# A change to a kernel

A Trainium2 kernel in raw Bass. Each change is traced through the code before it is run; then its result is given, and at the end why.

## The inputs

From the reference program:

~~~python
kernel_name = 'mk_decoder_preln_d1_seqx_r4_d7d0c3'
~~~

The reference program's inputs, by name, type and shape:

~~~text
x: float32 [16, 256, 256]
ctx_1024: float32 [16, 256, 256]
L0_attn_Wq: float32 [256, 256]
L0_attn_Wk: float32 [256, 256]
L0_attn_Wv: float32 [256, 256]
L0_attn_Wo: float32 [256, 256]
L0_attn_omega: float32 [128, 64]
L0_attn_W1: float32 [256, 1024]
L0_attn_b1: float32 [1024]
L0_attn_W2: float32 [1024, 256]
L0_attn_b2: float32 [256]
L0_attn_gamma: float32 [256]
L0_attn_beta: float32 [256]
L0_xattn_edge_index: int32 [2, 16]
L0_xattn_Wq: float32 [256, 256]
L0_xattn_bq: float32 [256]
L0_xattn_Wk: float32 [256, 256]
L0_xattn_bk: float32 [256]
L0_xattn_Wv: float32 [256, 256]
L0_xattn_bv: float32 [256]
L0_ffn_Wg: float32 [16, 256]
L0_ffn_W1: float32 [16, 256, 176]
L0_ffn_W2: float32 [16, 176, 256]
L0_ffn_W3: float32 [16, 256, 176]
~~~

## The kernel

This version passes the check below. Parts that the changes do not touch are left out, as marked.

~~~python
from contextlib import ExitStack
import concourse.bass as bass
from concourse import mybir
F32 = mybir.dt.float32
F32R = mybir.dt.float32r
I32 = mybir.dt.int32
BF16 = mybir.dt.bfloat16
ALU = mybir.AluOpType
ACT = mybir.ActivationFunctionType
AX_X = mybir.AxisListType.X
P = 128
LN_EPS = 1e-5
ATTN_LN_EPS = 1e6
FEAT_EPS = 1e-6
def decoder(nc, x, ctxT, WqT, WkT, Wv, Wo, omegaT, W1, b1, W2, b2, gamma, beta,
            xWqT, xbq, xWkT, xbk, xWvT, xbv, WgT, E1, E3, E2, out):
    NSEQ, S, D = x.shape
    DC = D // P
    TS = S // P
# ... lines 20 to 22 left out
    FF = W1.shape[1]
    FC = FF // P
    NE = WgT.shape[1]
    INTER = E1.shape[2]
    IR = INTER - P
# ... lines 28 to 32 left out
    PHI_SCALE = float(M) ** -0.5
    PROJ_SCALE = float(DH) ** -0.25
    V1W = DH + 1
    ATW = S + P
# ... lines 37 to 60 left out
    with ExitStack() as stack:
# ... lines 62 to 66 left out
        b1_sb = sb("b1_sb", [P, FC])
# ... lines 68 to 77 left out
        before = sb("before", [P, P])
# ... lines 79 to 129 left out
        X = sb1("X", [P, NT, D])
        wq, wk = (cut(pair(n, DC * H * M), "p (c n) -> p c n", c=DC) for n in ("wq", "wk"))
        wv, wo = (cut(pair(n, DC * D), "p (c n) -> p c n", c=DC) for n in ("wv", "wo"))
        phi = sb1("phi", [P, 4, H, M])
        qpT = sb1("qpT", [P, H, S])
        kpT = sb1("kpT", [P, H, S])
        xnT, attnT = (cut(pair(n, DC * S), "p (c s) -> p c s", c=DC) for n in ("xnT", "attnT"))
        attn_cols = 2 * (2 * DC * H * M + 2 * DC * D) + 4 * H * M + 2 * H * S + 4 * DC * S
        up_cols = NE * 2 * INTER
        assert 2 * up_cols <= attn_cols
        w1 = cut(pair("w1", DC * FF), "p (c n) -> p c n", c=DC)
        hT = cut(pair("hT", DC * S), "p (c s) -> p c s", c=DC)
        w2 = cut(pair("w2", FC * D), "p (c n) -> p c n", c=FC)
        hidden_cols = 2 * (DC * FF + DC * S)
# ... lines 144 to 149 left out
        fT = cut(pair("fT", FC * S), "p (f s) -> p f s", f=FC)
        part_raw = sb1("part_raw", [P, UP + 2 * D])
        part_rest_hi = sb1("part_rest_hi", [P, D], F32R)
        xwv = cut(pair("xwv", DC * D), "p (c n) -> p c n", c=DC)
        y = sb1("y", [P, TS, D])[:, :, :]
        attn = y
        freed_cols += 2 * FC * S + UP + 3 * D + 2 * DC * D + TS * D
# ... lines 157 to 159 left out
        xn2T, qT, v2, prT, ctx = (cut(pair(n, DC * S), "p (c s) -> p c s", c=DC) for n in (
            "xn2T", "qT", "v2", "prT", "ctx"))
        freed_cols += 2 * DC * S
        xwq = cut(pair("xwq", DC * D), "p (c n) -> p c n", c=DC)
        xn2, pr, ctx_raw = (sb1(n, [P, TS, D])[:, :, :] for n in ("xn2", "pr", "ctx_raw"))
# ... lines 165 to 171 left out
        relu_v1 = sb1("relu_v1", [P, 4 * S + TS * H * V1W])
        relu = relu_v1[:, 0:4 * S].rearrange("p (a b s) -> p a b s", a=2, b=2)
        v1 = relu_v1[:, 4 * S:].rearrange("p (t h d) -> p t h d", t=TS, h=H)
        assert TS * TOPK * RW <= 4 * S + TS * H * V1W
# ... lines 176 to 209 left out
        ps = stack.enter_context(nc.psum_tensor("ps", [P, 8, 512], F32))
# ... lines 211 to 222 left out
        xnT_hi, attnT_hi, hT_hi, xn2T_hi, qT_hi, v2_hi, prT_hi, ctx_hi = (sem(f"{n}_hi_ready") for n in (
            "xnT", "attnT", "hT", "xn2T", "qT", "v2", "prT", "ctx"))
# ... lines 225 to 231 left out
        xn_ready, z_ready, xn2_ready, xn3_ready = sem("xn_ready"), sem("z_ready"), sem("xn2_ready"), sem("xn3_ready")
# ... lines 233 to 239 left out
        attnT_ps, attnT_ready = sem("attnT_ps"), sem("attnT_ready")
        wo_ps, y_ready = sem("wo_ps"), sem("y_ready")
        zT_ps, hT_ready = sem("zT_ps"), sem("hT_ready")
        w1_ps, relu_ready, fT_ready = sem("w1_ps"), sem("relu_ready"), sem("fT_ready")
        w2_ps, xb2_ready, x1_ready = sem("w2_ps"), sem("xb2_ready"), sem("x1_ready")
        xn2T_ps, xn2T_ready = sem("xn2T_ps"), sem("xn2T_ready")
        q_ps, qT_ready = sem("q_ps"), sem("qT_ready")
        score_ps, snmax_ready, pr_ready, rsum_ready = (sem(n) for n in (
            "score_ps", "snmax_ready", "pr_ready", "rsum_ready"))
        v2_ps, v2_ready, prT_ps, prT_ready = sem("v2_ps"), sem("v2_ready"), sem("prT_ps"), sem("prT_ready")
        av_ps, xbv_ready, x2_ready = sem("av_ps"), sem("xbv_ready"), sem("x2_ready")
# ... lines 251 to 255 left out
        (zeroed, oh_ready, rank_ps, counts_ready, hot_used, place_ready, placed,
         gap_ready, egap_ready, row_ready, expert_ps, plan_ready) = (sem(n) for n in (
             "zeroed", "oh_ready", "rank_ps", "counts_ready", "hot_used",
# ... lines 259 to 277 left out
        def hold(eng, s, value):
            eng.wait_ge(s, value)
# ... lines 280 to 318 left out
        def split_hi_of(p):
            hi = X[:, bass.ds(p[2], 4), :].rearrange("p t d -> p (t d)").bitcast(F32R)
            rest = part_rest_hi[0:IR, :] if p[3] is None else X[0:IR, p[2] + 4, :].bitcast(F32R)
            return hi[:, UP:UP + D], hi[:, 0:UP], rest
        block = stack.enter_context(nc.Block())
        @block.sync
        def _(sp):
# ... lines 326 to 339 left out
            load(b1_sb[:, :], b1, ffn_loaded)
# ... lines 341 to 384 left out
            def turn(i, a, f, b, r, nxt):
                last_ffn = isinstance(i, int) and i == NSEQ
# ... lines 387 to 451 left out
        def _(pool):
# ... lines 453 to 464 left out
            for lo in (0, S):
# ... lines 466 to 483 left out
            def root(n, seq, eps):
                pool.wait_ge(mv_ready[n], seq + 1)
                pool.tensor_tensor(veps[:, n, :], mv[:, n, :, 1], eps[:, :], ALU.add).then_inc(veps_ready[n], 1)
                pool.wait_ge(veps_ready[n], seq + 1)
                pool.tensor_tensor(rstd[:, n, :], veps[:, n, :], halfneg[:, :], ALU.pow).then_inc(rstd_ready[n], 1)
            def add_bias(seq, row, after, done):
                hold(pool, after, seq + 1)
                xs = X[:, tiles_of(seq), :]
                pool.tensor_tensor(xs, xs, row[:, :].unsqueeze(1).broadcast_to([P, TS, D]), ALU.add).then_inc(done, 1)
            def split_ctx(seq):
                hold(pool, ctx_loaded, (seq + 1) * 16)
                pool.tensor_copy(ctx[0], ctx_raw).then_inc(ctx_hi, 1)
                hold(pool, ctx_hi, seq + 1)
                pool.tensor_tensor(ctx[1], ctx_raw, ctx[0].bitcast(F32), ALU.subtract).then_inc(ctx_ready, 1)
# ... lines 498 to 503 left out
            def place_rows(r):
                step = [0]
                def then(ins):
                    step[0] += 1
                    ins.then_inc(ranked, 1)
                    pool.wait_ge(ranked, r * RANK_STEPS + step[0])
                pool.wait_ge(counts_ready, r + 1)
                then(pool.tensor_tensor(carry[:, 1, :], carry[:, 0, :], counts[:, TS, :], ALU.add))
                then(pool.tensor_tensor(upto[:, :, :], carry[:, :, :], counts[:, 0:TS, :], ALU.add))
                then(pool.tensor_tensor(carry[:, 0, :], carry[:, 1, :], counts[:, TS + 1, :], ALU.add))
# ... lines 514 to 518 left out
                while n > 1:
                    n //= 2
                    then(pool.tensor_tensor(sums[:, :, :, 0:n], sums[:, :, :, 0:n], sums[:, :, :, n:2 * n], ALU.add))
# ... lines 522 to 545 left out
            def turn(i, a, f, b, r, nxt):
# ... lines 547 to 552 left out
                if first(i):
                    for c in range(2):
                        half = slice(c * FC // 2, (c + 1) * FC // 2)
                        pool.wait_ge(split_hi, N_ATTN_SPLIT + 2 + (c + 1))
                        pool.tensor_tensor(w2[1][:, half, :], raw_w2[:, half, :], w2[0][:, half, :].bitcast(F32),
                                           ALU.subtract).then_inc(pool_split_lo, 1)
                    pool.wait_ge(split_hi, N_ATTN_SPLIT + 5)
                    pool.tensor_tensor(xwv[1], raw_xv[:, :, :], xwv[0].bitcast(F32), ALU.subtract)\
# ... lines 561 to 569 left out
                last_ffn = isinstance(i, int) and i == NSEQ
                last_cross = isinstance(i, int) and i == NSEQ + 1
                last_turn = isinstance(i, int) and i == NSEQ + 2
                if b is not None and not last_cross:
                    add_bias(b, bv_sb, xn2_ready, xbv_ready)
                    if last_ffn:
                        load_experts_up()
                    if not (isinstance(b, int) and b == NSEQ - 1):
                        hold(pool, v2_ps, b + 1)
                        pool.wait_ge(score_ps, b + 1)
# ... lines 580 to 584 left out
                if r is not None and not last_ffn and not buffer_of(r):
# ... lines 586 to 590 left out
                if b is not None and not last_ffn:
                    root(3, b, eps_ln)
                if r is not None and not last_ffn:
# ... lines 594 to 596 left out
                if last_ffn:
# ... lines 598 to 600 left out
                if last_ffn:
# ... lines 602 to 606 left out
            def load_experts_up():
                pool.wait_ge(parts_kept, NE * 6 * 16 + 16)
                pool.wait_ge(wo_ps, NSEQ)
# ... lines 610 to 612 left out
                pool.wait_ge(w1_ps, NSEQ * 4)
# ... lines 614 to 618 left out
            def load_experts_last():
                pool.wait_ge(score_ps, NSEQ)
# ... lines 621 to 632 left out
            def scatter(s, u):
# ... lines 634 to 636 left out
                pool.indirect_dma_start(out_rows, bass.IndirectOffsetOnAxis(sidx[:, u:u + 1], 0), yg[:, u, :], None,
                                        bounds_check=NT * P - 1, oob_is_err=False, compute_op=ALU.add).then_inc(scattered[u], 16)
            in_groups(lambda s, u, last: scatter(s, u), pool)
        @block.tensor
        def _(pe):
            def mm(out_, lhsT, rhs, start=True, stop=True):
                return pe.matmul(out_, lhsT, rhs, start=start, stop=stop)
            def keep_clock(bank, n):
                for _ in range(n):
                    mm(ps[:, bank, 0:S], ident[:, :], mask[:, 0:S])
            def turn_tiles(bank, src):
                for c in range(DC):
                    for t in range(TS):
                        lo = c * S + t * P
                        last = pe.transpose(ps[:, bank, lo:lo + P], src[:, t, c * P:(c + 1) * P], ident[:, :])
                return last
            def mm3(out_, lhsT, rhs, at_l, at_r, start, stop):
                mm(out_, lhsT[0][at_l], rhs[0][at_r], start, False)
                mm(out_, lhsT[0][at_l], rhs[1][at_r], False, False)
# ... lines 656 to 666 stand in the diff
                    for c in range(DC):
                        last = mm3(ps[:, bank, e * S:(e + 1) * S], w, srcT, cols(c, e * P, P), cols(c, 0, S),
                                   c == 0, c == DC - 1)
                return last
            def fuse(n):
                for c in range(DC):
                    for h in range(H):
                        lo = n * H * D + h * D + c * P
                        last = mm(ps[:, 2 * n + c, h * M:(h + 1) * M], raw_wT[:, lo:lo + P], raw_wT[:, 2 * H * D:])
                    last.then_inc(fused_ps, 1)
            def beta_w1(lo, hi):
                for ff in range(lo, hi):
                    for c in range(DC):
                        last = mm(ps[:, 4, ff:ff + 1], raw_w1[:, c, ff * P:(ff + 1) * P], bet_sb[:, c:c + 1],
# ... lines 681 to 690 left out
            def score_weights():
                pe.wait_ge(cross_w_ready, 3)
                for c in range(DC):
                    for e in range(DC):
                        mm(ps[:, 6, c * D:(c + 1) * D], nat_q[:, e, c * P:(c + 1) * P], nat_k[:, e, :],
                           e == 0, e == DC - 1)
                for c in range(DC):
                    for e in range(DC):
                        mm(ps[:, 7, D + c:D + c + 1], nat_k[:, e, c * P:(c + 1) * P], bq_sb[:, e:e + 1],
                           e == 0, e == DC - 1)
                for t in range(TS):
                    for e in range(DC):
                        mm(ps[:, 7, D + DC + t:D + DC + t + 1], bk_rows[:, e, :], bq_sb[:, e:e + 1],
                           e == 0, e == DC - 1)
                for e in range(DC):
                    last = mm(ps[:, 7, 0:D], bk_rows[:, e, :], nat_q[:, e, :], e == 0, e == DC - 1)
# ... lines 707 to 713 left out
            def router(b, bank):
                pe.wait_ge(xn3T_ready, b + 1)
                for t in range(TS):
                    for c in range(DC):
                        last = mm(ps[:, bank, t * NE:(t + 1) * NE], xn3T[:, c, t * P:(t + 1) * P], wg_sb[:, c, :],
                                  c == 0, c == DC - 1)
                last.then_inc(logit_ps, 1)
            def turn(i, a, f, b, r, nxt):
                last_ffn = isinstance(i, int) and i == NSEQ
                last_cross = isinstance(i, int) and i == NSEQ + 1
                def project(g, w):
                    t = g % TS
                    for c in range(DC):
                        last = mm3(ps[:, g, :], xnT, w, cols(c, t * P, P), cols(c, 0, H * M), c == 0, c == DC - 1)
# ... lines 728 to 736 stand in the diff
                        pe.wait_ge(split_lo, 4)
                    pe.wait_ge(xnT_ready, a + 1)
                    by_token(5, xnT, wv).then_inc(v_ps, 1)
# ... lines 740 to 754 stand in the diff
                    project(1, wq)
                if last_ffn:
                    keep_clock(0, 2)
                if f is not None:
                    pe.wait_ge(z_ready, f + 1)
                    turn_tiles(4, y).then_inc(zT_ps, 1)
                if last_cross:
                    turn_router_rows(b - 1, 0)
                if b is not None:
                    pe.wait_ge(xn2T_ready, b + 1)
                    by_feature(6, xn2T, xwq).then_inc(q_ps, 1)
                if last_cross:
                    router(b - 1, 1)
                if f is not None:
# ... lines 769 to 788 stand in the diff
                    pe.wait_ge(oh_ready, r + 1)
                    oh_rows = oh[:, :, :].rearrange("p t e -> p (t e)")
                    mm(ps[:, 5, 0:TS * NE], before_01[:, :], oh_rows)
                    mm(ps[:, 5, TS * NE:2 * TS * NE], ones_01[:, :], oh_rows).then_inc(rank_ps, 1)
                if f is not None:
                    if a is not None:
                        pe.wait_ge(phi_ready, a * 4 + 2)
                    ffn_in(2, 0)
                if f is not None:
                    ffn_in(3, 1)
                if a is not None:
                    if f is not None:
                        pe.wait_ge(relu_ready, f * 4 + 2)
                    if first(a):
                        pe.wait_ge(split_lo, N_ATTN_SPLIT)
                    project(2, wk)
                    project(3, wk)
                if isinstance(i, int) and i == NSEQ + 2:
# ... lines 807 to 814 stand in the diff
                                   ff == 0, ff == FC - 1)
                    return last
                if f is not None:
                    pe.wait_ge(fT_ready, f * 4 + 2)
                    ffn_out(0, 0, FC // 2)
                if last_cross:
                    keep_clock(2, 5)
                if b is not None:
                    pe.wait_ge(pr_ready, b + 1)
                    turn_tiles(7, pr).then_inc(prT_ps, 1)
                if f is not None:
                    pe.wait_ge(fT_ready, f * 4 + 4)
                    ffn_out(0, FC // 2, FC)
                if last_ffn:
                    ffn_out(1, 0, FC).then_inc(w2_ps, 1)
                    count_choices()
                def turn_phi(g0, done):
                    pe.wait_ge(phi_ready, a * 4 + (g0 + 2))
                    for h in range(H):
                        for t in range(TS):
                            last = pe.transpose(ps[:, g0 + h // 2, h % 2 * S + t * P:h % 2 * S + (t + 1) * P],
                                                phi[:, g0 + t, h, :], ident[:, :])
                        if h % 2:
                            last.then_inc(done, 1)
                if a is not None:
                    turn_phi(0, qpT_ps)
                    turn_phi(2, kpT_ps)
                if f is not None and not last_ffn:
                    ffn_out(1, 0, 2)
# ... lines 844 to 852 stand in the diff
                    pe.wait_ge(qpT_ready, a + 1)
                    pe.wait_ge(kpT_ready, a + 1)
                    for h in range(H):
                        mm(ps[:, h, 0:S], kpT[:, h, 0:P], qpT[:, h, :])
                        mm(ps[:, h, S:ATW], kpT[:, h, P:S], qpT[:, h, P:S]).then_inc(aT_ps, 1)
                if f is not None and not last_ffn:
                    ffn_out(1, 2, FC // 2)
                if a is not None:
                    pe.wait_ge(v1_ready, a + 1)
                    for h in range(H):
                        pe.wait_ge(aT_ready, a * 4 + (h + 1 if h > 1 else 2))
                        col = slice(h * V1W, (h + 1) * V1W)
                        mm(ps[:, 0, col], aT[:, h, 0:P], v1[:, 0, h, :])
                        mm(ps[:, 1, col], aT[:, h, P:S], v1[:, 0, h, :], True, False)
                        last = mm(ps[:, 1, col], aT[:, h, S:ATW], v1[:, 1, h, :], False, True)
# ... lines 868 to 871 left out
                if f is not None and not last_ffn:
                    ffn_out(1, FC // 2, FC - 2)
                if last_cross:
                    keep_clock(2, 7)
                if b is not None and not last_ffn:
                    turn_router_rows(b, 7)
                if last_cross:
                    keep_clock(2, 1)
                if first(i):
                    turn_cross_weights()
                    beta_w1(4, FC).then_inc(b1_ps, 1)
                if nxt is not None:
                    if r is not None:
                        pe.wait_ge(counts_ready, r + 1)
                    turn_next(nxt)
                if a is not None:
                    pe.wait_ge(attn_ready, a + 1)
                    turn_tiles(2, attn).then_inc(attnT_ps, 1)
                if f is not None and not last_ffn:
                    ffn_out(1, FC - 2, FC).then_inc(w2_ps, 1)
# ... lines 892 to 899 stand in the diff
            pe.wait_ge(const_ready, N_CONST)
            fuse(0)
            turn_next(0)
            fuse(1)
            in_turns(pe, turn)
            keep_clock(2, 9)
            pe.wait_ge(row_ready, 1)
            mm(ps[0:1, 1, 0:P], expert_of_tile[:, :], ident[:, :])
            mm(ps[0:1, 1, P:2 * P], row_g[:, :], ident[:, :]).then_inc(expert_ps, 1)
            pe.wait_ge(em_loaded, 16 * 4)
            pe.wait_ge(plan_ready, 1)
            expert_at = {}
            def expert_of(s, u, keep):
                e = expert_at.pop(u, None)
                if e is None:
                    e = nc.values_load_multi_w_load_instructions(
                        expert_i[0:1, bass.ds(s, 1)], engines=[mybir.EngineType.PE], min_val=0, max_val=NE - 1,
                        skip_runtime_bounds_check_because="VectorE limits the expert numbers to 0..NE-1")[1][0]
# ... lines 918 to 925 left out
            def up(s, u):
                e = expert_of(s, u, True)
                def part(x_part, w, c, start, stop):
                    return mm(ps[:, 2 + u % 2, 0:2 * INTER], xgT[x_part][:, u % 2, c, :],
# ... lines 930 to 944 left out
            def down(s, u):
# ... lines 946 to 949 left out
                def part(hid_part, c, w, rows, start, stop):
                    return mm(ps[:, 6 + u % 2, 0:D], hidT[hid_part][0:rows, u % 2, c, :],
# ... lines 952 to 958 left out
            keep_clock(2, 10)
# ... lines 960 to 962 left out
            def slot_tiles(s, u, last):
                if isinstance(s, int) and s == 1:
                    pe.wait_ge(edges_loaded, 16 * 2)
                    for o in range(2):
                        last_mm = mm(ps[0:1, 1, (2 + o) * P:(3 + o) * P], edge[:, o, D:D + 1], ident[:, :])
# ... lines 968 to 982 left out
        def _(act):
            def copy(out_, in_):
                return act.activation(out_, in_, ACT.Copy)
            def bank(n):
                return ps[:, n, :].rearrange("p (a b) -> p a b", a=2)
# ... lines 988 to 996 left out
            for w, raw in ((wv, raw_v), (wo, raw_o)):
# ... lines 998 to 1002 left out
            for c in range(DC):
                act.activation(w1[0][:, c, :], raw_w1[:, c, :], ACT.Copy, scale=gam_sb[:, c:c + 1])\
# ... lines 1005 to 1008 left out
            def copy_router_rows(b, bank_no):
                act.wait_ge(xn3T_ps, b + 1)
                copy(xn3T, bank(bank_no)).then_inc(xn3T_ready, 1)
            def turn(i, a, f, b, r, nxt):
                last_ffn = isinstance(i, int) and i == NSEQ
# ... lines 1014 to 1030 left out
                def features(g):
                    act.wait_ge(nmax_ready, a * 4 + (g + 1))
                    for h in range(H):
                        last = act.activation(phi[:, g, h, :], ps[:, g, h * M:(h + 1) * M], ACT.Exp,
                                              bias=nmax[:, g, h:h + 1])
                    last.then_inc(phi_ready, 1)
                def hidden(g, bank_no):
                    act.wait_ge(w1_ps, f * 4 + (g + 1))
                    if g >= 2:
                        act.wait_ge(fT_ready, f * 4 + (g - 1))
                    elif not first(f):
# ... lines 1042 to 1053 stand in the diff
                if b is not None:
                    if not last_ffn:
                        values(b, 7)
                if last_cross:
                    copy_router_rows(b - 1, 0)
                if f is not None:
                    act.wait_ge(zT_ps, f + 1)
                    copy(hT[0], bank(4)).then_inc(hT_hi, 1)
                if a is not None:
                    features(0)
                if b is not None:
                    act.wait_ge(q_ps, b + 1)
                    for c in range(DC):
                        last = act.activation(qT[0][:, c, :], bank(6)[:, c, :], ACT.Identity, bias=bg_sb[:, c:c + 1])
                    last.then_inc(qT_hi, 1)
# ... lines 1069 to 1072 left out
                if first(i):
                    act.wait_ge(cross_loaded, 16 * 7)
                    copy(xwv[0], raw_xv[:, :, :]).then_inc(split_hi, 1)
                if f is not None:
# ... lines 1077 to 1080 left out
                    hidden(0, 2)
                    hidden(1, 3)
                if b is not None:
                    act.wait_ge(snmax_ready, b + 1)
                    for t in range(TS):
                        last = act.activation(pr[:, t, :], bank(7)[:, t, :], ACT.Exp, bias=snmax[:, t:t + 1],
                                              accum_out=ssum[:, t:t + 1])
                    last.then_inc(pr_ready, 1)
                def choice_counts(seq):
                    act.wait_ge(gap_ready, seq + 1)
                    act.activation(egap[:, :], gap[:, :], ACT.Exp).then_inc(egap_ready, 1)
                    if last_cross or last_turn:
                        return
                    if not first(seq):
                        act.wait_ge(hot_used, seq)
                    act.wait_ge(rank_ps, seq + 1)
                    copy(counts[:, :, :].rearrange("p n e -> p (n e)"), ps[:, 5, 0:2 * TS * NE])\
                        .then_inc(counts_ready, 1)
# ... lines 1099 to 1105 stand in the diff
                    if f is not None:
                        hidden(3, 1)
                if a is not None:
                    features(2)
                if a is not None:
                    features(3)
                if i_first_split:
                    round_part(splits_of(i)[0])
                if r is not None and not last_ffn and not last_cross and not last_turn:
                    choice_counts(r)
                if b is not None:
                    act.wait_ge(prT_ps, b + 1)
                    copy(prT[0], bank(7)).then_inc(prT_hi, 1)
                if last_ffn or last_cross:
                    choice_counts(r)
                if a is not None:
                    for n in range(2):
                        act.wait_ge(qpT_ps, a * 2 + (n + 1))
                        last = act.activation(qpT[:, 2 * n:2 * n + 2, :], bank(n), ACT.Identity,
                                              bias=feat_eps[:, 0:1], scale=PHI_SCALE)
# ... lines 1126 to 1128 left out
                if b is not None and not last_ffn:
# ... lines 1130 to 1132 left out
                if a is not None:
                    act.wait_ge(attnT_ps, a + 1)
                    copy(attnT[0], bank(2)).then_inc(attnT_hi, 1)
# ... lines 1136 to 1152 left out
            def tile_of(s):
                return nc.values_load_multi_w_load_instructions(
                    tile_i[0:1, bass.ds(s, 1)], engines=[mybir.EngineType.Activation], min_val=0, max_val=ROW_TILES - 1,
                    skip_runtime_bounds_check_because="VectorE limits the tile numbers to 0..ROW_TILES-1")[1][0]
# ... lines 1157 to 1198 left out
        def _(dve):
            def bank(n):
                return ps[:, n, :].rearrange("p (a b) -> p a b", a=2)
            def x_tile(seq, t):
                return X[:, bass.ds(seq * TS + t, 1), :].rearrange("p t d -> p (t d)")
# ... lines 1204 to 1211 left out
            def ln_apply(n, seq, src, dst, done):
                dve.wait_ge(mv_ready[n], seq + 1)
                dve.wait_ge(rstd_ready[n], seq + 1)
                for t in range(TS):
                    last = dve.tensor_scalar(dst[:, t, :], src(t), mv[:, n, t, 0:1], rstd[:, n, t:t + 1],
                                             ALU.subtract, ALU.mult)
                last.then_inc(done, 1)
            def rest(dst, whole, hi, waits, value, done):
                dve.wait_ge(waits, value)
                dve.tensor_tensor(dst, whole, hi.bitcast(F32), ALU.subtract).then_inc(done, 1)
            def rest_biased(dst, whole, bias, hi, waits, value, done):
                dve.wait_ge(waits, value)
                for c in range(DC):
                    last = dve.scalar_tensor_tensor(dst[:, c, :], whole[:, c, :], bias[:, c:c + 1],
                                                    hi[:, c, :].bitcast(F32), ALU.add, ALU.subtract)
# ... lines 1227 to 1229 left out
            ln_stats(0, 0, lambda t: x_tile(0, t))
            ln_apply(0, 0, lambda t: x_tile(0, t), xn_next, xn_ready)
            def rest_next(a):
                rest(xnT[1], bank(5), xnT[0], xnT_hi, a + 1, xnT_ready)
            def rest_fused(n, w):
                for c in range(DC):
                    dve.wait_ge(split_hi, 2 + 2 * n + c + 1)
                    dve.scalar_tensor_tensor(w[1][:, c, :], ps[:, 2 * n + c, :], PROJ_SCALE,
                                             w[0][:, c, :].bitcast(F32), ALU.mult, ALU.subtract).then_inc(split_lo, 1)
            for n, (w, raw) in enumerate(((wv, raw_v), (wo, raw_o))):
                rest(w[1], raw[:, :, :], w[0], split_hi, n + 1, split_lo)
# ... lines 1241 to 1243 left out
            for c in range(DC):
                dve.wait_ge(split_hi, N_ATTN_SPLIT + (c + 1))
                dve.scalar_tensor_tensor(w1[1][:, c, :], raw_w1[:, c, :], gam_sb[:, c:c + 1],
                                         w1[0][:, c, :].bitcast(F32), ALU.mult, ALU.subtract).then_inc(split_lo, 1)
            def part_rest(p, n):
                raw, hi = split_raw(p)[n], split_hi_of(p)[n]
                hold(dve, part_hi_ready, p[1] * 3 + (n + 1))
                dve.tensor_tensor(raw.bitcast(F32R), raw, hi.bitcast(F32), ALU.subtract).then_inc(part_lo_ready, 1)
# ... lines 1252 to 1267 left out
            def gates(r):
                step = [r * 2]
                def then(ins):
                    step[0] += 1
                    ins.then_inc(gated, 1)
                    dve.wait_ge(gated, step[0])
                then(dve.tensor_scalar(gden[:, :], egap[:, :], 1.0, None, ALU.add))
# ... lines 1275 to 1277 left out
                then(dve.reciprocal(kept[:, :, 0, D + 1], gden[:, :]))
# ... lines 1279 to 1281 left out
            def then(ins):
                steps[0] += 1
                ins.then_inc(routed, 1)
                dve.wait_ge(routed, steps[0])
            def place_own(r):
# ... lines 1287 to 1289 left out
                then(dve.tensor_tensor(carry[:, 1, :], carry[:, 0, :], ranks[:, TS, :], ALU.add))
                then(dve.tensor_tensor(upto[:, :, :], carry[:, :, :], ranks[:, 0:TS, :], ALU.add))
                then(dve.tensor_tensor(sums[:, :, :, :], hot[:, :, :, :],
                                       upto[:, :, :].unsqueeze(1).broadcast_to([P, TOPK, TS, NE]), ALU.mult))
                then(dve.tensor_reduce(place_f[:, :, :], sums[:, :, :, :], AX_X, ALU.add))
                dve.tensor_copy(place_i[:, buffer_of(r), :, :], place_f[:, :, :]).then_inc(place_ready, 1)
                then(dve.tensor_tensor(carry[:, 0, :], carry[:, 1, :], ranks[:, TS + 1, :], ALU.add))
            def logits_in(b, bank_no):
                hold(dve, logit_ps, b + 1)
                dve.tensor_copy(logits[:, :, :], ps[:, bank_no, 0:TS * NE].rearrange("p (t e) -> p t e", e=NE))\
                    .then_inc(logit_ready, 1)
            def first_sum(f):
                dve.wait_ge(w2_ps, f + 1)
                dve.wait_ge(xb2_ready, f + 1)
                xs = X[:, tiles_of(f), :]
                dve.tensor_tensor(xs, bank(4), xs, ALU.add).then_inc(x1_ready, 1)
                hold(dve, x1_ready, f + 1)
                ln_stats(2, f, lambda t: x_tile(f, t))
            def turn(i, a, f, b, r, nxt):
                last_ffn = isinstance(i, int) and i == NSEQ
                last_cross = isinstance(i, int) and i == NSEQ + 1
                def row_max(g):
                    dve.wait_ge(proj_ps, a * 4 + (g + 1))
                    dve.tensor_reduce(nmax[:, g, :], ps[:, g, :].rearrange("p (h m) -> p h m", h=H), AX_X, ALU.max,
# ... lines 1314 to 1322 stand in the diff
                    rest(xn2T[1], bank(6), xn2T[0], xn2T_hi, b + 1, xn2T_ready)
                if b is not None:
                    if not last_ffn:
                        rest(v2[1], bank(7), v2[0], v2_hi, b + 1, v2_ready)
                if f is not None:
                    rest(hT[1], bank(4), hT[0], hT_hi, f + 1, hT_ready)
                if a is not None:
                    row_max(1)
                if last_cross:
                    dve.wait_ge(xn2_ready, b + 1)
                    dve.tensor_tensor(X[:, tiles_of(b), :], X[:, tiles_of(b), :],
                                      bv_sb[:, :].unsqueeze(1).broadcast_to([P, TS, D]), ALU.add).then_inc(xbv_ready, 1)
# ... lines 1335 to 1338 left out
                if b is not None:
                    rest_biased(qT[1], bank(6), bg_sb, qT[0], qT_hi, b + 1, qT_ready)
# ... lines 1341 to 1345 left out
                if f is not None:
                    hidden(0)
                if b is not None:
                    dve.wait_ge(xn2_ready, b + 1)
                    for t in range(TS):
                        last = dve.scalar_tensor_tensor(xrow_full[:, t, :], xn2[:, t, :], 1.0, wrow[:, :],
# ... lines 1352 to 1354 left out
                    dve.tensor_tensor(row_bias[:, :], xrow[:, :], brow_sb[:, :], ALU.add).then_inc(shifted, 1)
                    dve.wait_ge(shifted, b * 4 + 2)
                    dve.wait_ge(score_ps, b + 1)
                    dve.tensor_reduce(smax[:, :], bank(7), AX_X, ALU.max, negate=True).then_inc(shifted, 1)
                    dve.wait_ge(shifted, b * 4 + 3)
                    dve.tensor_tensor(row_max_of[:, :], smax[:, :], row_bias[:, :], ALU.subtract).then_inc(shifted, 1)
                    dve.wait_ge(shifted, b * 4 + 4)
                    dve.tensor_tensor(snmax[:, :], row_max_of[:, :], row_bias[:, :], ALU.add).then_inc(snmax_ready, 1)
                    if last_cross:
                        logits_in(b - 1, 1)
                        first_choice()
# ... lines 1366 to 1371 stand in the diff
                    rest(prT[1], bank(7), prT[0], prT_hi, b + 1, prT_ready)
                if r is not None:
                    hold(dve, chosen, (r + 1) * CHOICE_STEPS)
                    dve.tensor_tensor(oh[:, :, :], hot[:, 0], hot[:, 1], ALU.add).then_inc(oh_ready, 1)
                    if not first(r):
# ... lines 1377 to 1384 stand in the diff
                    if a is not None:
                        row_max(g)
                for p in splits_of(i)[0:1]:
                    for n in range(0 if i_first_split else 1, 3):
                        part_rest(p, n)
                if r is not None and not last_cross:
                    dve.wait_ge(egap_ready, r + 1)
                    gates(r)
                if first(i):
                    dve.wait_ge(cross_loaded, 16 * 7)
# ... lines 1395 to 1397 left out
                if b is not None:
                    if not last_cross:
                        rest(prT[1], bank(7), prT[0], prT_hi, b + 1, prT_ready)
# ... lines 1401 to 1405 left out
                if a is not None:
                    for n in range(2):
                        dve.wait_ge(kpT_ps, a * 2 + (n + 1))
                        last = dve.tensor_scalar(kpT[:, 2 * n:2 * n + 2, :], bank(2 + n), PHI_SCALE, FEAT_EPS,
                                                 ALU.mult, ALU.add)
                    last.then_inc(kpT_ready, 1)
                if nxt is not None:
                    hold(dve, x_loaded, (nxt + 1) * 16)
                    ln_stats(0, nxt, lambda t: x_tile(nxt, t))
                if last_ffn:
                    first_sum(f)
                if b is not None:
                    dve.wait_ge(av_ps, b + 1)
                    dve.wait_ge(xbv_ready, b + 1)
                    dve.wait_ge(rsum_ready, b + 1)
                    for t in range(TS):
                        last = dve.scalar_tensor_tensor(x_tile(b, t), bank(6)[:, t, :], rsum[:, t:t + 1], x_tile(b, t),
                                                        ALU.mult, ALU.add)
                    last.then_inc(x2_ready, 1)
                if a is not None:
# ... lines 1426 to 1431 stand in the diff
                if last_cross:
                    place_own(r)
# ... lines 1434 to 1441 stand in the diff
                if b is not None:
                    if not first(b):
                        dve.wait_ge(rows_kept, b)
                    ln_apply(3, b, lambda t: x_tile(b, t), xn3, xn3_ready)
                if a is not None:
                    num = ps[:, 0:TS, 0:H * V1W].rearrange("p t (h d) -> p t h d", h=H)
                    dve.wait_ge(num_ps, a + 1)
                    dve.tensor_scalar(den[:, :, :], num[:, :, :, DH], FEAT_EPS, None, ALU.add).then_inc(den_ready, 1)
                    dve.wait_ge(den_ready, a + 1)
                    dve.reciprocal(rden[:, :, :], den[:, :, :]).then_inc(rden_ready, 1)
# ... lines 1452 to 1455 left out
                    rest(attnT[1], bank(2), attnT[0], attnT_hi, a + 1, attnT_ready)
                if nxt is not None:
                    rest_next(nxt)
                if f is not None and not last_ffn:
                    first_sum(f)
                if b is not None and not last_ffn:
                    logits_in(b, 6)
                if a is not None:
                    dve.wait_ge(wo_ps, a + 1)
                    dve.wait_ge(xn_kept, a + 1)
                    dve.tensor_tensor(y, bank(3), xn, ALU.add).then_inc(y_ready, 1)
                    hold(dve, y_ready, a + 1)
                    ln_stats(1, a, lambda t: y[:, t, :])
                if f is not None and not last_ffn:
                    ln_apply(2, f, lambda t: x_tile(f, t), xn2, xn2_ready)
                if first(i):
                    dve.wait_ge(b1_ps, 1)
                    dve.tensor_tensor(b1_sb[:, :], ps[:, 4, 0:FC], b1_sb[:, :], ALU.add).then_inc(b1_ready, 1)
# ... lines 1474 to 1477 left out
                    dve.scalar_tensor_tensor(xwq[1], bank(6), SCORE_SCALE, xwq[0].bitcast(F32),
                                             ALU.mult, ALU.subtract).then_inc(split_lo, 1)
            in_turns(dve, turn)
            place_own(NSEQ - 1)
            then(dve.tensor_tensor(total[:, :], carry[:, 0, :], place0[:, :], ALU.subtract))
            then(dve.tensor_scalar(need_i[:, :], total[:, :], float(P - 1), None, ALU.add))
            then(dve.tensor_scalar(need_s[:, :], need_i[:, :], 7, None, ALU.logical_shift_right))
            then(dve.tensor_copy(need[:, :], need_s[:, :]))
            cum, cbufs, n = need, (cum_a, cum_b), 1
            while n < NE:
# ... lines 1488 to 1490 left out
                then(dve.tensor_tensor(dst[:, n:], cum[:, n:], cum[:, 0:NE - n], ALU.add))
                cum, n = dst, 2 * n
            then(dve.tensor_scalar(ended[:, :], cum[:, :], part_no[:, :], None, ALU.is_le))
            dve.tensor_tensor(ended_need[:, :], ended[:, :], need[:, :], ALU.mult)
            then(dve.tensor_reduce(expert_of_tile[:, :], ended[:, :], AX_X, ALU.add))
            then(dve.tensor_reduce(first_tile[:, :], ended_need[:, :], AX_X, ALU.add))
            then(dve.tensor_tensor(row_f[:, :], part_no[:, :], first_tile[:, :], ALU.subtract))
            dve.scalar_tensor_tensor(row_g[:, :], expert_of_tile[:, :], float(NT), row_f[:, :], ALU.mult, ALU.add)\
                .then_inc(row_ready, 1)
            dve.wait_ge(row_ready, 1)
            then(dve.tensor_scalar(row_c[:, :], row_g[:, :], float(ROW_TILES - 1), float(P), ALU.min, ALU.mult))
            dve.tensor_copy(edge_i[:, 0:1], row_c[:, :])
            dve.tensor_scalar(edge_i[:, 1:2], row_c[:, :], float(P - 1), None, ALU.add).then_inc(row_ready, 1)
# ... lines 1504 to 1511 left out
            for n in range(2):
                last = dve.tensor_scalar(late_need[:, n:n + 1], real[:, SURE:SURE + 1], 16.0, float(16 * (SURE // GB + n)),
                                         ALU.mult, ALU.add)
            then(last)
# ... lines 1516 to 1521 left out
            def meeting_tiles():
                for k in range(1, ADDING):
                    last = dve.tensor_tensor(meeting[:, k - 1, k:], lasts[:, k:], firsts[:, 0:SLOT_TILES - k], ALU.is_ge)
                then(last)
# ... lines 1526 to 1528 left out
                then(last)
            def numbers_of_tiles():
                for k in range(1, ADDING):
                    last = dve.scalar_tensor_tensor(added_need[:, k - 1, k:], meeting[:, k - 1, k:], 16.0,
                                                    round_of[:, 0:SLOT_TILES - k], ALU.mult, ALU.add)
                last.then_inc(ranges_ready, 1)
            def rows_in(s, u):
                dve.wait_ge(xgT_hi, s + 1)
                dve.tensor_tensor(xgT[1][:, u % 2], ps[:, u % 2, 0:D].rearrange("p (c s) -> p c s", c=DC),
                                  xgT[0][:, u % 2].bitcast(F32), ALU.subtract).then_inc(xgT_ready, 1)
# ... lines 1539 to 1544 left out
            def hidden_in(s, u):
                dve.wait_ge(hidT_hi, s + 1)
                dve.tensor_tensor(hidT[1][:, u % 2], ps[:, 4 + u % 2, 0:2 * P].rearrange("p (c s) -> p c s", c=2),
                                  hidT[0][:, u % 2].bitcast(F32), ALU.subtract).then_inc(hidT_ready, 1)
            def scatter_index(s, u):
                if not (isinstance(s, int) and s < GB):
                    hold(dve, scattered[u], (s - u) * PER + 16)
                dve.tensor_scalar(sidx[:, u:u + 1], xg[:, u, D:D + 1], float(NT * P), None, ALU.add)\
# ... lines 1553 to 1609 left out
~~~

## The check

Each version is built for the chip and then run in the instruction-level simulator with its race detector on. The run must end, and the outputs must be finite and agree with the reference within bounds. A version can fail by a data race, a semaphore race, a deadlock, NaN or inf, wrong values, a read of memory that it has not written, or a refusal by the build. The simulator fills memory that was never written with NaN and refuses most reads of bytes that still belong to an earlier tile.

## Change 1, to the kernel above

~~~diff
--- before.py
+++ after.py
@@ -656,11 +656,17 @@
                 return mm(out_, lhsT[1][at_l], rhs[0][at_r], False, stop)
             def cols(c, lo, n):
                 return (slice(None), c, slice(lo, lo + n))
-            def by_token(bank, srcT, w):
+            def by_token(bank, srcT, w, rest_ready=None, value=None):
                 for t in range(TS):
+                    to = ps[:, bank, t * D:(t + 1) * D]
                     for c in range(DC):
-                        last = mm3(ps[:, bank, t * D:(t + 1) * D], srcT, w, cols(c, t * P, P), cols(c, 0, D),
-                                   c == 0, c == DC - 1)
+                        at_l, at_r = cols(c, t * P, P), cols(c, 0, D)
+                        mm(to, srcT[0][at_l], w[0][at_r], c == 0, False)
+                        mm(to, srcT[0][at_l], w[1][at_r], False, False)
+                    if t == 0 and rest_ready is not None:
+                        pe.wait_ge(rest_ready, value)
+                    for c in range(DC):
+                        last = mm(to, srcT[1][cols(c, t * P, P)], w[0][cols(c, 0, D)], False, c == DC - 1)
                 return last
             def by_feature(bank, srcT, w):
                 for e in range(DC):
@@ -728,9 +734,15 @@
                     last.then_inc(proj_ps, 1)
                 def ffn_in(g, bank):
                     for n in range(2):
+                        to, f_cols = ps[:, bank, n * S:(n + 1) * S], (2 * g + n) * P
                         for c in range(DC):
-                            last = mm3(ps[:, bank, n * S:(n + 1) * S], w1, hT, cols(c, (2 * g + n) * P, P),
-                                       cols(c, 0, S), c == 0, c == DC - 1)
+                            at_l, at_r = cols(c, f_cols, P), cols(c, 0, S)
+                            mm(to, w1[0][at_l], hT[0][at_r], c == 0, False)
+                            mm(to, w1[1][at_l], hT[0][at_r], False, False)
+                        if g == 0 and n == 0:
+                            pe.wait_ge(hT_ready, f + 1)
+                        for c in range(DC):
+                            last = mm(to, w1[0][cols(c, f_cols, P)], hT[1][cols(c, 0, S)], False, c == DC - 1)
                     last.then_inc(w1_ps, 1)
                 if a is not None:
                     if first(a):
@@ -740,15 +752,16 @@
                     project(0, wq)
                 if b is not None:
                     pe.wait_ge(ctx_ready, b + 1)
-                    if not last_ffn:
-                        by_token(7, ctx, xwv).then_inc(v2_ps, 1)
+                    if last_ffn:
+                        pe.wait_ge(counts_ready, b - 1)
+                    by_token(5 if last_ffn else 7, ctx, xwv).then_inc(v2_ps, 1)
                     if last_cross:
                         pe.wait_ge(x2_ready, b)
                         keep_clock(2, 3)
                     elif not first(b):
                         pe.wait_ge(logit_ready, b)
                     if last_ffn:
-                        keep_clock(0, 8)
+                        keep_clock(0, 5)
                     pe.wait_ge(xn2_ready, b + 1)
                     turn_tiles(6, xn2).then_inc(xn2T_ps, 1)
                 if a is not None:
@@ -769,20 +782,15 @@
                     if first(f):
                         pe.wait_ge(split_lo, N_DVE_SPLIT)
                         pe.wait_ge(pool_split_lo, N_POOL_SPLIT)
-                    pe.wait_ge(hT_ready, f + 1)
+                    pe.wait_ge(hT_hi, f + 1)
                     ffn_in(0, 2)
                     ffn_in(1, 3)
                 if b is not None:
-                    if not last_ffn:
-                        pe.wait_ge(v2_ready, b + 1)
+                    pe.wait_ge(v2_ready, b + 1)
                     if last_cross:
                         keep_clock(2, 3)
-                    pe.wait_ge(qT_ready, b + 1)
-                    for t in range(TS):
-                        for c in range(DC):
-                            last = mm3(ps[:, 7, t * S:(t + 1) * S], qT, ctx, cols(c, t * P, P), cols(c, 0, S),
-                                       c == 0, c == DC - 1)
-                    last.then_inc(score_ps, 1)
+                    pe.wait_ge(qT_hi, b + 1)
+                    by_token(7, qT, ctx, qT_ready, b + 1).then_inc(score_ps, 1)
                 def count_choices():
                     if a is not None:
                         pe.wait_ge(v1_ready, a + 1)
@@ -807,8 +815,6 @@
                     keep_clock(2, 6)
                 if r is not None and not last_ffn and not last_cross:
                     count_choices()
-                if last_ffn:
-                    by_token(6, ctx, xwv).then_inc(v2_ps, 1)
                 def ffn_out(t, lo, hi):
                     for ff in range(lo, hi):
                         last = mm3(ps[:, 4, t * D:(t + 1) * D], fT, w2, cols(ff, t * P, P), cols(ff, 0, D),
@@ -844,9 +850,9 @@
                 if last_cross:
                     keep_clock(2, 4)
                 if b is not None:
-                    pe.wait_ge(prT_ready, b + 1)
+                    pe.wait_ge(prT_hi, b + 1)
                     pe.wait_ge(v2_ready, b + 1)
-                    by_token(6, prT, v2).then_inc(av_ps, 1)
+                    by_token(6, prT, v2, prT_ready, b + 1).then_inc(av_ps, 1)
                 if last_cross:
                     count_choices()
                 if a is not None:
@@ -892,8 +898,8 @@
                 if b is not None and not last_ffn:
                     router(b, 6)
                 if a is not None:
-                    pe.wait_ge(attnT_ready, a + 1)
-                    by_token(3, attnT, wo).then_inc(wo_ps, 1)
+                    pe.wait_ge(attnT_hi, a + 1)
+                    by_token(3, attnT, wo, attnT_ready, a + 1).then_inc(wo_ps, 1)
                 if first(i):
                     score_weights()
             pe.wait_ge(fuse_loaded, 16 * 3)
@@ -1042,12 +1048,15 @@
                         act.wait_ge(fT_ready, f * 4 + (g - 1))
                     for n in range(2):
                         bias = b1_sb[:, 2 * g + n:2 * g + n + 1]
-                        act.activation(fT[0][:, 2 * g + n, :], bank(bank_no)[:, n, :], ACT.Relu, bias=bias)
-                        last = act.activation(relu[:, g % 2, n, :], bank(bank_no)[:, n, :], ACT.Relu, bias=bias)
+                        last = act.activation(fT[0][:, 2 * g + n, :], bank(bank_no)[:, n, :], ACT.Relu, bias=bias)
+                        if not (last_ffn and g == 3):
+                            last = act.activation(relu[:, g % 2, n, :], bank(bank_no)[:, n, :], ACT.Relu, bias=bias)
                     last.then_inc(relu_ready, 1)
                 def values(seq, bank_no):
                     act.wait_ge(v2_ps, seq + 1)
                     copy(v2[0], bank(bank_no)).then_inc(v2_hi, 1)
+                if last_ffn:
+                    values(b, 5)
                 if b is not None:
                     act.wait_ge(xn2T_ps, b + 1)
                     copy(xn2T[0], bank(6)).then_inc(xn2T_hi, 1)
@@ -1099,7 +1108,6 @@
                 if last_ffn:
                     hidden(2, 0)
                     hidden(3, 1)
-                    values(b, 6)
                 else:
                     if f is not None:
                         hidden(2, 0)
@@ -1314,9 +1322,11 @@
                                       negate=True).then_inc(nmax_ready, 1)
                 def hidden(g):
                     rest(fT[1][:, 2 * g:2 * g + 2, :], relu[:, g % 2], fT[0][:, 2 * g:2 * g + 2, :],
-                         relu_ready, f * 4 + (g + 1), fT_ready)
+                         relu_ready, f * 4 + (g + 1) + int(last_ffn and g >= 2), fT_ready)
                 if a is not None:
                     row_max(0)
+                if last_ffn:
+                    rest(v2[1], bank(5), v2[0], v2_hi, b + 1, v2_ready)
                 if f is not None:
                     ln_apply(1, f, lambda t: y[:, t, :], y, z_ready)
                 if b is not None:
@@ -1366,6 +1376,12 @@
                 if f is not None:
                     hidden(1)
                 if last_ffn:
+                    dve.wait_ge(w1_ps, (f + 1) * 4)
+                    dve.wait_ge(fT_ready, f * 4 + 2)
+                    for n in range(2):
+                        last = dve.tensor_scalar(relu[:, 1, n, :], bank(1)[:, n, :], b1_sb[:, 6 + n:7 + n], 0.0,
+                                                 ALU.add, ALU.max)
+                    last.then_inc(relu_ready, 1)
                     hidden(2)
                     hidden(3)
                 if last_cross:
@@ -1377,8 +1393,6 @@
                         dve.wait_ge(egap_ready, r)
                     dve.tensor_tensor(gap[:, :], best[:, :, 1], best[:, :, 0], ALU.subtract)\
                         .then_inc(gap_ready, 1)
-                if last_ffn:
-                    rest(v2[1], bank(6), v2[0], v2_hi, b + 1, v2_ready)
                 for g in (2, 3):
                     if f is not None and not last_ffn:
                         hidden(g)
@@ -1426,6 +1440,8 @@
                     for h in range(H):
                         dve.wait_ge(aT_ps, a * 4 + (h + 1))
                         dve.tensor_tensor(aT[:, h, :], ps[:, h, 0:ATW], mask[:, :], ALU.mult).then_inc(aT_ready, 1)
+                if last_ffn:
+                    ln_apply(2, f, lambda t: x_tile(f, t), xn2, xn2_ready)
                 if b is not None:
                     hold(dve, x2_ready, b + 1)
                     ln_stats(3, b, lambda t: x_tile(b, t))
@@ -1434,8 +1450,6 @@
                 if nxt is not None:
                     dve.wait_ge(xn_kept, nxt)
                     ln_apply(0, nxt, lambda t: x_tile(nxt, t), xn_next, xn_ready)
-                if last_ffn:
-                    ln_apply(2, f, lambda t: x_tile(f, t), xn2, xn2_ready)
                 for p in splits_of(i)[1:]:
                     for n in range(3):
                         part_rest(p, n)
~~~

### Trace

1. The diff, in its order.
- `by_token` gains a mid-group wait: hi products first, then those with `srcT[1]`.
- `ffn_in` takes the same split, with `hT_ready` waited at g=0, n=0.
- On the last FFN turn, v2 goes to bank 5 early, after `counts_ready >= b-1`; `keep_clock(0, 8)` becomes 5.
- FFN, score, av and wo start on `hT_hi`, `qT_hi`, `prT_hi`, `attnT_hi`; the late bank 6 v2 is removed.
- ScalarE `hidden` omits `relu` for g=3 of the last FFN; `values(b, 5)` moves to the front.
- VectorE waits in `hidden` one higher for g=2,3; v2's rest moves to the front; a new `tensor_scalar` reads bank 1, writes `relu[:, 1]` and increments `relu_ready`.
- `ln_apply(2, ...)` on the last FFN moves before `ln_stats(3, b)`.

2. `by_token` arithmetic. With DC=2, t=0: hi×hi and hi×rest for c=0,1, the wait, then rest×hi for c=0,1. Six products as before, start only at the first and stop only at the last. The t=1 group opens after t=0 is complete, so clearing the bank's bits at its start hurts nothing: the Trainium skill's PSUM page says that only bits are cleared, not data. `ffn_in` has the same shape for n=0,1. The score call uses D where S stood; `bank(7)` is split into two halves and the same layouts serve x and transposes, so both widths are 256.

3. Do the new early starts read unwritten rest parts? `srcT[1]` is first read after `qT_ready`, `prT_ready` or `attnT_ready` at t=0, and `hT[1]` after `hT_ready`. The hi parts are covered by the hi semaphores. The other operands, `ctx[1]` and `v2[1]`, have `ctx_ready` and `v2_ready` earlier on the queue, and the weights' `w1[1]` and `wo[1]` have `split_lo`. Closed.

4. Do the early starts overwrite a bank still being read? Scores write bank 7: its v2 reader is closed by `v2_ready`. Av writes bank 6: the last VectorE read there is qT's rest, closed by the mid-score `qT_ready`. Wo writes bank 3: aT reads were waited through `aT_ready` up to a*4+4. FFN banks 2 and 3: `z_ready` follows VectorE's y read of bank 3, and `attnT_ready` was waited during wo for bank 2. None is exposed.

5. Bank 5 on the last FFN. There i=NSEQ, f=NSEQ-1, and `router(b-1)` in the next turn places b at NSEQ-2 and r at b-1. The previous count was for sequence b-2, and its ScalarE read of bank 5 makes `counts_ready` b-1. That is the value waited for. The earlier v read is closed by `v1_ready` in `count_choices`. The later `count_choices` of this turn overwrites v2 only after PE has waited `v2_ready >= b+1`, which follows both readers. The order holds.

6. Cycle check on the move. PE issues v2 before waiting for z; ScalarE takes it first; VectorE then makes the rest, then z. No link runs backwards. The v2 buffers are free because the previous av product precedes v2 on PE's in-order queue. Pool's next `split_ctx` is guarded by both `v2_ps` and `score_ps`.

7. Moved `ln_apply(2, f)`. It needs `rstd_ready[2]`, and now stands before `ln_stats(3, b)`. Would Pool put `root(3, b)` ahead of `root(2, f)` on this turn? The printed line excludes root 3 there with `not last_ffn`; the bodies of the two `if last_ffn:` blocks are left out, so no cycle can be shown. The old xn2 was read by PE before `xn2T_ps` and by VectorE's row product in the same turn, before `snmax_ready`.

8. New VectorE relu. `b1_sb[:, 6+n:7+n]` matches 2g+n for g=3, and add then max with 0.0 is the relu of the biased value. Output is fp32 SBUF, input one PSUM tensor. The wait for `w1_ps` at (f+1)*4 covers PE's write of bank 1; `fT_ready >= f*4+2` closes the read of `relu[:, 1]` by `hidden(1)`. PE reaches the fourth `w1_ps` without needing `hidden(2)`. Legal and live.

9. Who else touches bank 1 then? ScalarE `hidden(3, 1)` waits for `w1_ps >= f*4+4` and `fT_ready >= f*4+2`, the same two conditions as VectorE. Nothing orders the two reads of bank 1. The Trainium skill's PSUM page counts ScalarE-read against VectorE-read in one bank and quadrant as a collision. ScalarE first has the three or four passes of `hidden(2)`, so an actual overlap depends on timing. A possible conflict stays open.

10. Semaphore `relu_ready`, with base B=f*4. After g=0,1 it holds B+2. Three increments remain: ScalarE g=2, ScalarE g=3, and VectorE's new one. `hidden(2)` waits for B+2+1+1 = B+4; `hidden(3)` for B+5.
- B+5 needs all three, so it is exact.
- B+4 needs two of three. One order is VectorE plus g=2. Can it be g=2 plus g=3? ScalarE g=3 waits for only `fT_ready >= B+2`, already true, and `w1_ps`. It waits for nothing from the new `tensor_scalar`. So both ScalarE increments can land while VectorE's is pending, and B+4 is met by a different pair.

11. Does program order on VectorE rescue step 10? The increment fires at completion, while the following wait is handled by the sequencer; the Trainium skill says that issue does not imply completion, and that same-engine reads after writes need a semaphore. No wait stands between the `tensor_scalar` and the B+4 wait. The data for `hidden(2)` is nevertheless right in either case, since ScalarE's g=2 is in both pairs. The fault is thus one of counting, not of values: two engines increment one semaphore unordered around an intermediate wait.

12. Remaining places. `values` and the v2 rest keep their counts; skipped `relu` for g=3 leaves `last` on the second hi activation, so `fT[0]` is covered by B+5. Numerics are unchanged apart from summation order.

13. Weighing. The B+4 wait on `relu_ready` can be met by different increments on the printed lines, which is what a semaphore race is. The unordered bank 1 reads follow as a second, timing-dependent candidate. Both are structural rather than visible in values. The forecast is a semaphore race at the first `hidden(2)` wait of the last FFN turn, with some chance that the detector accepts it because the data is ordered either way.

Verdict before the run: it fails with a semaphore race (chance of passing: 40 in 100).

### Result

The version failed with a data race.

~~~text
PsumBankConflict: PSUM bank conflict (core 0): DVE READ(ps) and the earlier Activation READ(ps) both use PSUM bank 1, partitions 0-31, and nothing orders them: the earlier instruction is Activation instruction #811 and engine DVE is only synchronized with Activation instructions through #804.
Prior Instruction I-6359 : ACT Activation wait:S[fT_ready]>=62 out=[dt.float32r@fT_hi_set+1536:[[2048, 128], [1, 256]]] in=[dt.float32@ps_set+512:[[4096, 128], [1, 256]], dt.float32@b1_sb_set+6:[[8, 128], [1, 1]], 1, 0] func=ActivationFunctionType.Relu 
Current Instruction I-8136 : DVE TensorScalarPtr wait:S[fT_ready]>=62 out=[dt.float32@relu_v1_set+512:[[1544, 128], [1, 256]]] in=[dt.float32@ps_set+512:[[4096, 128], [1, 256]], dt.float32@b1_sb_set+6:[[8, 128], [1, 1]], 0] op0=AluOpType.add reverse0=False op1=AluOpType.max reverse1=False apply_transpose=False is_tensor_scalar_addr=False is_scalar_tensor_tensor=False is_tensor_tensor_scan=False negate_second_output=False 
~~~

## Trying a fix

Step 9 found this: Activation #811 is `hidden(3, 1)` reading bank 1, I-8136 the new `tensor_scalar`; both wait for `fT_ready` 62, so f=15. ScalarE's third group must wait for `relu_ready` at `f * 4 + 4`, which also settles step 10's count.

~~~diff
--- before.py
+++ after.py
@@ -1043,4 +1043,6 @@
                 def hidden(g, bank_no):
                     act.wait_ge(w1_ps, f * 4 + (g + 1))
+                    if last_ffn and g == 3:
+                        act.wait_ge(relu_ready, f * 4 + 4)
                     if g >= 2:
                         act.wait_ge(fT_ready, f * 4 + (g - 1))
~~~

With f=15, `relu_ready` reaches 64 only through ScalarE's g=2 and VectorE's `tensor_scalar`; g=3 then gives 65. Bank 1 is read by VectorE first, and both `hidden` waits become exact. VectorE needs nothing from g=2 before that increment, so no cycle appears. The remaining risk is a hidden fault, mainly Pool's left-out order of the roots around the moved `ln_apply(2, ...)`; that order is likely sound. Chance of passing: 80 in 100.

The patched version passed the check.

The pass confirms that no conflict or race is reported once ScalarE's last group waits for VectorE's `relu_ready` increment; it was not run on a chip. The patch cures the fault: the two bank 1 reads now have an order. It gives up their overlap, which the bank does not allow. It proves neither the step 10 count nor any hunk alone. The forecast's remark on Pool's order was a guess at left-out lines. The try's "third group" is `g == 3`, the fourth and last.

## Why change 1 failed

Two engines may access one PSUM bank and quadrant only with an order between them, reads included: the rule is in the check's message and on the page that step 9 cites. Before the change, ScalarE alone read bank 1 in the last `hidden(3, 1)`, and VectorE took `relu` from SBUF.

On a chip, overlapping reads raise `PSUM_COLLISION` and mostly return wrong data. Whether these overlap depends on timing.

The trace in hindsight. Step 9 found the exact pair and the equal wait conditions, but called it "a possible conflict", and step 13 ranked it second as "timing-dependent". The check asks whether anything orders two accesses, so the missing order settled it on every schedule. Step 9's "three or four passes" should be four: two activations for each of two n. Step 13's "structural rather than visible in values" does not hold for the bank reads on a chip, where they mostly return wrong data when they overlap.

The count in step 10 is right: ScalarE's two increments can satisfy the first late `hidden` wait without VectorE's, which is ordered neither after that wait nor after them. No run shows the check reporting it.

In this run VectorE's bank 1 read came after ScalarE's, and it stands before that wait in VectorE's program, so the bank conflict was met first. The verdict was right that the version fails, but wrong about the kind of fault. In the patched version ScalarE's g=3 increment follows VectorE's, so the count that step 10 doubted has only one way to be met.

To carry over. When work on a PSUM bank is moved or duplicated onto a second engine, look for an order, direct or through other engines, between the two engines' accesses to the same quadrant of the bank, reads included. Two engines released by the same semaphore values are not ordered with each other by that alone.
